# A change to a kernel

A Trainium2 kernel in raw Bass. Each change is traced through the code before it is run; then its result is given, and at the end why.

## The inputs

From the reference program:

~~~python
kernel_name = 'mk_perceiver_d2_seqx_r8_cfc1a9'
~~~

The reference program's inputs, by name, type and shape:

~~~text
x: float32 [2, 128, 256]
ctx_2048: float32 [2, 2048, 256]
mask_1xSxS2_ff0: float32 [1, 128, 2048]
L0_xattn_Wq: float32 [256, 2048]
L0_xattn_bq: float32 [2048]
L0_xattn_Wk: float32 [256, 512]
L0_xattn_bk: float32 [512]
L0_xattn_Wv: float32 [256, 512]
L0_xattn_bv: float32 [512]
L0_xattn_Wo: float32 [2048, 256]
L0_xattn_qn_w: float32 [128]
L0_xattn_kn_w: float32 [128]
L0_attn_w_qkv: float32 [768, 256]
L0_attn_w_swiglu: float32 [2048, 256]
L0_attn_w_out: float32 [256, 1024]
L0_ffn_router_w: float32 [256, 8]
L0_ffn_gate_w: float32 [8, 256, 256]
L0_ffn_up_w: float32 [8, 256, 256]
L0_ffn_down_w: float32 [8, 256, 256]
L0_ffn_shared_gate_w: float32 [256, 256]
L0_ffn_shared_up_w: float32 [256, 256]
L0_ffn_shared_down_w: float32 [256, 256]
L1_xattn_decay: float32 []
L1_xattn_W_in: float32 [256, 256]
L1_xattn_b_in: float32 [256]
L1_xattn_W_out: float32 [256, 256]
L1_xattn_b_out: float32 [256]
L1_xattn_gamma: float32 [256]
L1_xattn_beta: float32 [256]
L1_attn_q_kernel: float32 [256, 2048]
L1_attn_k_kernel: float32 [256, 512]
L1_attn_v_kernel: float32 [256, 512]
L1_attn_out_kernel: float32 [2048, 256]
L1_ffn_w_router: float32 [256, 32]
L1_ffn_corr_bias: float32 [32]
L1_ffn_gate_w: float32 [32, 256, 176]
L1_ffn_up_w: float32 [32, 256, 176]
L1_ffn_down_w: float32 [32, 176, 256]
L1_ffn_sh_gate_w: float32 [256, 352]
L1_ffn_sh_up_w: float32 [256, 352]
L1_ffn_sh_down_w: float32 [352, 256]
~~~

## The kernel

This version passes the check below. Parts that the changes do not touch are left out, as marked.

~~~python
from contextlib import ExitStack
import concourse.bass as bass
from concourse import mybir
from concourse.alu_op_type import AluOpType as ALU
F32 = mybir.dt.float32
F32R = mybir.dt.float32r
ACT = mybir.ActivationFunctionType
AX = mybir.AxisListType
P = 128
B = 2
D = 256
KD = D // P
NH, NKV = 16, 4
GH = NH // NKV
GW = GH * P
SE = 2048
NT = SE // P
NG = NKV * B
NC = SE // GW
FF = 1024
FB = FF // P
E0 = 8
E1, M1 = 32, 176
CH = 2
CW = CH * M1
IT = 8
NCH = IT // CH
BLOCKS = [(0, 2), (2, 5), (5, 8), (8, 11)]
SHW = 384
NB = IT * M1 // P
BIG = 3.0e38
SCALE = float(P) ** -0.5
KB = 1024
AT_CTX = 0
AT_S0 = 32 * KB
AT_S1 = 64 * KB
AT_V = 96 * KB
AT_QH = 128 * KB
AT_QL = 144 * KB
AT_MASK = 160 * KB
AT_K2 = 168 * KB
AT_M = 176 * KB
AT_SMALL = 186 * KB
SW = (0, 1, 3, 4)
def rope_at(u):
    return u + u // NKV + 1
def column(e):
    return bass.ds(e, 1) if not isinstance(e, int) else slice(e, e + 1)
def perceiver(nc, a, out, last_stage=6):
    ctx = ExitStack()
    base = (nc.sbuf_base + 31) // 32 * 32
    small = [AT_SMALL]
    def at(name, shape, offset, dtype=F32):
        n = 4
        for s in shape[1:]:
            n *= s
        assert base + offset + n <= nc.sbuf_usable_end, name
        return nc.alloc_sbuf_tensor_at(name, shape, dtype, offset=base + offset)
    def sb(name, *shape):
        t = at(name, [P, *shape], small[0])
        n = 4
        for s in shape:
            n *= s
        small[0] += (n + 31) // 32 * 32
        return t
    def sem(name):
        return ctx.enter_context(nc.semaphore(name))
    class Steps:
        def __init__(self, name):
            self.sem, self.n = sem(name), 0
        def __call__(self, ins):
            ins.then_inc(self.sem, 1)
            self.n += 1
            return self.n
    with ctx:
        ctxT = at("ctxT", [P, B, KD, SE], AT_CTX)
        S = at("S", [P, NT, GW], AT_S0)
# ... lines 78 to 80 left out
        KH, KL = ([at(f"{n}{i}", [P, SE], AT_S1 + (2 * i + j) * 8 * KB, F32R) for i in range(2)]
                  for j, n in enumerate(("KH", "KL")))
        wq = at("wq", [P, KD, NH * P], AT_S1 + 16 * KB)
        V = [at(f"V{i}", [P, NT, P], AT_V + 2 * i * 8 * KB) for i in range(2)]
        K = at("K", [P, SE], AT_V + 8 * KB)
# ... lines 86 to 88 left out
        QH = at("QH", [P, B, NKV, GW], AT_QH, F32R)
        QL = at("QL", [P, B, NKV, GW], AT_QL, F32R)
        OT = at("OT", [P, B, NKV, GW], AT_QH)
        maskT = at("maskT", [P, NT, P], AT_MASK)
        M = [at(f"M{i}", [P, GW], AT_M + i * 2 * KB) for i in range(2)]
# ... lines 94 to 106 left out
        hx = at("hx", [P, B, D], AT_MASK)
        yt = at("yt", [P, B, D], AT_MASK + 2 * KB)
# ... lines 109 to 148 left out
        def late(name, *shape):
            t = at(name, [P, *shape], late_at[0])
            n = 4
            for s in shape:
                n *= s
            late_at[0] += (n + 31) // 32 * 32
            assert late_at[0] <= AT_SMALL
            return t
# ... lines 157 to 173 left out
        xn = sb("xn", B, D)
        xnT = sb("xnT", KD, B * P)
        consts = sb("consts", 5, P)
        ident, tri, causal, cosT, sinT = (consts[:, i, :] for i in range(5))
        ones = sb("ones", P)
# ... lines 179 to 202 left out
        ps = [ctx.enter_context(nc.psum_tensor(f"ps{i}", [P, GW], F32)) for i in range(8)]
        SC = ps[0:3]
        PR = ps[3:5]
        QR = [ps[i] for i in (6, 7, 0, 1, 2, 3, 4, 6)]
        MISC, MB, PO = ps[5], ps[6], ps[7]
        in_x, in_consts, in_cols, in_bq, in_mask, in_bv = (
            sem(n) for n in ("in_x", "in_consts", "in_cols", "in_bq", "in_mask", "in_bv"))
        in_wq = [sem(f"in_wq{c}") for c in range(NKV)]
        in_wkv = sem("in_wkv")
        in_ctx = [[sem(f"in_ctx{b}{c}") for c in range(NC)] for b in range(B)]
        consts_set = sem("consts_set")
        var_ready, rstd_ready = sem("var_ready"), sem("rstd_ready")
        xn_ready, xT_done, xT_ready = sem("xn_ready"), sem("xT_done"), sem("xT_ready")
        q_done, q_biased, q_squared, q_summed = (sem(n) for n in ("q_done", "q_biased", "q_squared", "q_summed"))
        q_var, q_rstd, q_scaled = sem("q_var"), sem("q_rstd"), sem("q_scaled")
        qT_done, qT_ready = sem("qT_done"), sem("qT_ready")
        k_done, k_ready, v_done, v_ready = (sem(n) for n in ("k_done", "k_ready", "v_done", "v_ready"))
        kl_ready, ql_ready = sem("kl_ready"), sem("ql_ready")
        ksum_done, kvar_ready, krstd_ready = sem("ksum_done"), sem("kvar_ready"), sem("krstd_ready")
        s_done, s_ready, max_step = sem("s_done"), sem("s_ready"), sem("max_step")
        maxT_done, max_ready, mb_done = sem("maxT_done"), sem("max_ready"), sem("mb_done")
        sub_done, exp_done, psum_step = sem("sub_done"), sem("exp_done"), sem("psum_step")
# ... lines 225 to 251 left out
        guH_ready, guL_ready, dnH_ready, dnL_ready, xH_ready, xL_ready = (
            sem(n) for n in ("guH_ready", "guL_ready", "dnH_ready", "dnL_ready", "xH_ready", "xL_ready"))
# ... lines 254 to 259 left out
        def _(sp):
            sp.dma_start(x[:].rearrange("p b d -> p (b d)"), a["x"]).then_inc(in_x, 16)
            sp.dma_start(consts[:].rearrange("p b d -> p (b d)"), a["consts"]).then_inc(in_consts, 16)
            for c in range(NKV):
                sp.dma_start(wq[:, :, c * GW:(c + 1) * GW], a["wq"][:, :, c * GW:(c + 1) * GW]).then_inc(in_wq[c], 16)
            for c in range(NC):
                sp.dma_start(ctxT[:, 0, :, c * GW:(c + 1) * GW],
                             a["ctxT"][:, 0, :, c * GW:(c + 1) * GW]).then_inc(in_ctx[0][c], 16)
            sp.dma_start(maskT[:].rearrange("p t n -> p (t n)"), a["maskT"]).then_inc(in_mask, 16)
            for c in range(NC):
                sp.dma_start(ctxT[:, 1, :, c * GW:(c + 1) * GW],
                             a["ctxT"][:, 1, :, c * GW:(c + 1) * GW]).then_inc(in_ctx[1][c], 16)
            with sp.Fori(0, NKV - 1) as i:
                sp.wait_ge(ksum_done, 2 * i + 2)
                sp.dma_start(wkv[:], a["wkv"][:, i + 1, :]).then_inc(in_wkv, 16)
            sp.wait_ge(ksum_done, NG)
            sp.wait_ge(csum_ready, B * KD)
            sp.dma_start(wo[:].rearrange("p h d -> p (h d)"), a["wo"]).then_inc(in_wo, 16)
            sp.dma_start(wqkv[:].rearrange("p k n -> p (k n)"), a["wqkv"]).then_inc(in_w2, 16)
            sp.dma_start(wout[:].rearrange("p k n -> p (k n)"), a["wout"]).then_inc(in_w2, 16)
            sp.dma_start(win[:].rearrange("p k n -> p (k n)"), a["win"]).then_inc(in_lin, 16)
            sp.wait_ge(s_done, NG * NT)
            sp.dma_start(wlin[:].rearrange("p k n -> p (k n)"), a["wlin"]).then_inc(in_lin, 16)
            sp.dma_start(wsw[:].rearrange("p k n -> p (k n)"), a["wsw"]).then_inc(in_wsw, 16)
            sp.wait_ge(proj_done, 2)
            sp.dma_start(w0[:].rearrange("p e k n -> p (e k n)"), a["w0"]).then_inc(in_e0, 16)
            sp.dma_start(d0[:].rearrange("p e k n -> p (e k n)"), a["d0"]).then_inc(in_e0, 16)
            sp.wait_ge(proj_done, 4)
            sp.dma_start(wkv5[:].rearrange("p k n -> p (k n)"), a["wkv5"]).then_inc(in_kv5, 16)
            sp.dma_start(wq5[:].rearrange("p k n -> p (k n)"), a["wq5"]).then_inc(in_w5, 16)
            sp.dma_start(wo5[:].rearrange("p k n -> p (k n)"), a["wo5"]).then_inc(in_w5, 16)
            sp.wait_ge(proj_done, 6)
            sp.dma_start(gush[:].rearrange("p k n -> p (k n)"), a["gush"]).then_inc(in_sh, 16)
            sp.dma_start(dnsh[:].rearrange("p k n -> p (k n)"), a["downsh"]).then_inc(in_sh, 16)
            def load_chunk(c, turn):
                lo, hi = BLOCKS[c]
                sp.dma_start(gu1[c][:].rearrange("p k n -> p (k n)"),
                             a["gu1"].rearrange("p (i c) n -> p i c n", c=NCH)[:, turn, c, :]).then_inc(in_gu[c], 16)
                return (dn1[:, lo:hi, :], a["down1"].rearrange("p (i k) n -> p i k n", k=NB)[:, turn, lo:hi, :])
            for c in range(NCH):
                sp.dma_start(*load_chunk(c, 0)).then_inc(in_dn[c], 16)
            with sp.Fori(0, E1 // IT - 1) as i:
                for c in range(NCH):
                    sp.wait_ge(guL_ready, NCH * i + c + 2)
                    down = load_chunk(c, i + 1)
                    sp.wait_ge(dnL_ready, NCH * i + c + 2)
                    sp.dma_start(*down).then_inc(in_dn[c], 16)
            for b in range(B):
                sp.wait_ge(x_ready, b + 1)
                sp.dma_start(out[:, b * D:(b + 1) * D], x[:, b, :]).then_inc(out_stored, 16)
            sp.wait_ge(out_stored, 16 * B)
# ... lines 311 to 319 left out
            def rsqrt(dst, src, n):
                return nc.gpsimd.tensor_tensor(dst, src, halfneg[:, 0:n], ALU.pow)
# ... lines 322 to 325 left out
            def key_norms(g, b):
                pool.wait_ge(kvar_ready, g + 1)
                rsqrt(krstd[:, b, :], kvar[:, b, :], NT).then_inc(krstd_ready, 1)
            def sum_probs(g, b, tiles):
                for j in tiles:
                    pool.wait_ge(exp_done, g * NT + j + 1)
                    if j > 1:
                        pool.wait_ge(psum_step, g * (NT - 1) + j - 1)
                    nc.gpsimd.tensor_tensor(psums[b][:], S[:, 0, :] if j == 1 else psums[b][:],
                                            S[:, j, :], ALU.add).then_inc(psum_step, 1)
            def key_lows(g, b):
                for t in range(NC):
                    pool.wait_ge(k_ready, NC * g + t + 1)
                    chunk = slice(t * GW, (t + 1) * GW)
                    nc.gpsimd.tensor_tensor(KL[b][:, chunk], K[:, chunk], KH[b][:, chunk].bitcast(F32),
                                            ALU.subtract).then_inc(kl_ready, 1)
            def half(n, b, scores=True, keys=True):
                if keys:
                    key_lows(n + 2, b)
                if scores:
                    sum_probs(n + 1, 1 - b, range(1, 7))
                if keys:
                    key_norms(n + 2, b)
                if scores:
                    sum_probs(n + 1, 1 - b, range(7, NT))
# ... lines 351 to 357 left out
            def norms(requests):
                for n, width in requests:
                    pool.wait_ge(var_ready, n)
                    rsqrt(rstd[:, 0:width], var[:, 0:width], width).then_inc(rstd_ready, 1)
            def expert_low(e, par):
                pool.wait_ge(w0H_ready, e + 1)
                nc.gpsimd.tensor_tensor(w0L[par][:], w0[:, e], w0H[par][:].bitcast(F32),
                                        ALU.subtract).then_inc(w0L_ready, 1)
# ... lines 366 to 376 left out
            def gate_up_low(step, par, src, width):
                pool.wait_ge(guH_ready, step + 1)
                nc.gpsimd.tensor_tensor(guL[par][:, :, 0:width], src[:], guH[par][:, :, 0:width].bitcast(F32),
                                        ALU.subtract).then_inc(guL_ready, 1)
# ... lines 381 to 385 left out
        def _(act):
# ... lines 387 to 403 left out
            def key_chunk(g, b, t):
                act.wait_ge(k_done, NC * g + t + 1)
                if not isinstance(g, int) or g:
                    act.wait_ge(kl_ready, NC * (g - 1) + t + 1)
                nc.scalar.activation(K[:, t * GW:(t + 1) * GW], PR[t % 2][:], ACT.Identity, bias=bk)
                nc.scalar.activation(KH[b][:, t * GW:(t + 1) * GW], PR[t % 2][:], ACT.Identity, bias=bk)
                nc.scalar.activation(K2[:, t * GW:(t + 1) * GW], PR[t % 2][:], ACT.Square,
                                     bias=bk).then_inc(k_ready, 1)
            def value_chunk(g, b, t):
                act.wait_ge(v_done, NC * g + t + 1)
                nc.scalar.activation(V[b][:, 4 * t:4 * t + 4, :].rearrange("p t d -> p (t d)"), PR[t % 2][:],
                                     ACT.Copy).then_inc(v_ready, 1)
            def outputs(g, b, kvh):
                act.wait_ge(o_scaled, g + 1)
                nc.scalar.activation(OT[:, b, kvh, :], OT[:, b, kvh, :], ACT.Identity,
                                     bias=bv[:, column(kvh)]).then_inc(o_ready, 1)
            def exps(g, b, tiles):
                for j in tiles:
                    act.wait_ge(sub_done, g * NT + j + 1)
                    nc.scalar.activation(S[:, j, :], S[:, j, :], ACT.Exp).then_inc(exp_done, 1)
            def half(n, b, kvh, scores=True, pv=True, keys=True):
                after = [0, 0, 0, 0, 1, 3, 5, 7, NT]
                for t in range(2 * NC):
                    if keys:
                        (key_chunk if t < NC else value_chunk)(n + 2, b, t % NC)
                    if t == NC - 1 and pv:
                        outputs(n, b, kvh)
                    if scores:
                        exps(n + 1, 1 - b, range(after[t], after[t + 1]))
# ... lines 433 to 447 left out
            def silu_tables():
                nc.scalar.activation(warm[:], ones[:, 0:1], ACT.Silu)
# ... lines 450 to 464 left out
            for e in range(2):
                nc.scalar.activation(w0H[e][:], w0[:, e], ACT.Copy).then_inc(w0H_ready, 1)
                nc.scalar.activation(d0H[e][:], d0[:, e], ACT.Copy).then_inc(d0H_ready, 1)
            for f in range(FB):
                act.wait_ge(sw_done, f + 1)
# ... lines 470 to 472 left out
            def silu0(e, par, batches=range(B)):
                for b in batches:
                    act.wait_ge(gu0_done, B * e + b + 1)
                    nc.scalar.activation(sg0[:, par, b, :], ps[1 + 2 * par + b][:, 0:D], ACT.Silu,
                                         scale=sel0[:, b, column(e)]).then_inc(silu0_done, 1)
            def turned0(e):
                act.wait_ge(t0_done, e + 1)
                nc.scalar.activation(hT0H[:].rearrange("p k b t -> p (k b t)"), ps[5][:], ACT.Copy).then_inc(hT0_ready, 1)
            def gates_high(e, par):
                nc.scalar.activation(w0H[par][:], w0[:, e], ACT.Copy).then_inc(w0H_ready, 1)
            def down_high0(e, par):
                act.wait_ge(down0_done, e - 1)
                nc.scalar.activation(d0H[par][:], d0[:, e], ACT.Copy).then_inc(d0H_ready, 1)
            def step0(e, par, more=True, gates=True, downs=True):
                turned0(e)
                if more:
                    silu0(e + 1, 1 - par)
                if gates:
                    gates_high(e + 3, 1 - par)
                if downs:
                    down_high0(e + 2, par)
            act.wait_ge(max0_ready, 1)
            nc.scalar.activation(r0s[:], r0m[:, 0], ACT.Tanh, scale=0.5).then_inc(tanh0_ready, 1)
            silu0(0, 0)
            gates_high(2, 0)
            act.wait_ge(sel0_ready, 1)
            step0(0, 0)
            with act.Fori(0, 2) as i:
                step0(2 * i + 1, 1)
                step0(2 * i + 2, 0)
            step0(E0 - 3, 1)
# ... lines 504 to 507 left out
            def turned5(r, dst):
                act.wait_ge(t5_done, r + 1)
                nc.scalar.activation(dst, ps[2][:].rearrange("p (h t) -> p h t", h=GH), ACT.Copy).then_inc(t5_ready, 1)
            for s in range(B * NKV + 2):
                b, c = divmod(s, NKV)
                if s < B * NKV and c == 0:
                    act.wait_ge(p5_done, 6 * b + 2)
                    nc.scalar.activation(V5[:, b].rearrange("p g d -> p (g d)"), ps[1][:], ACT.Copy).then_inc(v5_ready, 1)
                u = s - 1
                if 0 <= u < B * NKV:
# ... lines 518 to 520 left out
                if 0 <= s - 2:
                    act.wait_ge(pT5_done, s - 1)
                    nc.scalar.activation(PT5[:].rearrange("p h t -> p (h t)"), ps[3][:], ACT.Copy).then_inc(pT5_ready, 1)
                    act.wait_ge(o5_done, s - 1)
                    nc.scalar.activation(OT5[:].rearrange("p h t -> p (h t)"), ps[5][:], ACT.Copy).then_inc(o5_ready, 1)
                if 0 <= u < B * NKV:
                    act.wait_ge(soft5, u + 1)
# ... lines 528 to 532 left out
            def silu6(step, width, batches=range(B)):
                for b in batches:
                    act.wait_ge(gu6_done, B * step + b + 1)
                    nc.scalar.activation(sg6[:, b, 0:width], ps[2 * b][:, 0:width], ACT.Silu).then_inc(silu6_done, 1)
            def turned6(step, n):
                for b in range(B):
                    act.wait_ge(t6_done, B * step + b + 1)
                    nc.scalar.activation(hTH[:, b, 0:n, :].rearrange("p k t -> p (k t)"), ps[4 + b][:, 0:n * P],
                                         ACT.Copy).then_inc(hTH_ready, 1)
            def gate_up_high(step, par, src, width):
                nc.scalar.activation(guH[par][:, :, 0:width], src[:], ACT.Copy).then_inc(guH_ready, 1)
            def down_high(step, par, src, n):
                nc.scalar.activation(dnH[par][:, 0:n], src, ACT.Copy).then_inc(dnH_ready, 1)
            def split_gate_up(step, c, turn):
                act.wait_ge(in_gu[c], 16 * (turn + 1))
                gate_up_high(step, (c + 1) % 2, gu1[c], 2 * CW)
            def split_down(step, c, turn, first=False):
                lo, hi = BLOCKS[c]
                act.wait_ge(in_dn[c], 16 * (turn + 1))
                if not first:
                    act.wait_ge(d6_done, step - 1)
                down_high(step, (c + 1) % 2, dn1[:, lo:hi], hi - lo)
            def step6(step, n, more=True, gu_next=None, dn_next=None):
                if more:
                    silu6(step + 1, CW, range(1))
                turned6(step, n)
                if more:
                    silu6(step + 1, CW, range(1, B))
                if gu_next:
                    split_gate_up(step + 3, *gu_next)
                if dn_next:
                    split_down(step + 2, *dn_next)
            def after(c, n, turn):
                return (c + n) % NCH, turn + (c + n) // NCH
            act.wait_ge(in_sh, 32)
            gate_up_high(0, 0, gush, 2 * SHW)
            split_gate_up(1, 0, 0)
            down_high(0, 0, dnsh[:], SHW // P)
            split_down(1, 0, 0, first=True)
            act.wait_ge(r1_done, 1)
            nc.scalar.activation(sc1[:, 0].rearrange("p b e -> p (b e)"), ps[4][:, 0:B * E1], ACT.Exp,
                                 scale=-1.0).then_inc(exp1_done, 1)
            silu_tables()
            silu6(0, SHW)
            split_gate_up(2, 1, 0)
            step6(0, SHW // P, gu_next=(2, 0), dn_next=(1, 0))
            with act.Fori(0, E1 // IT - 1) as i:
                for c in range(NCH):
                    step6(NCH * i + c + 1, BLOCKS[c][1] - BLOCKS[c][0], gu_next=after(c, 3, i), dn_next=after(c, 2, i))
# ... lines 582 to 586 left out
        def _(dve):
            def norm_stats(src, n):
                for b in range(B):
                    c = dve_step(nc.vector.bn_stats(stats[:, b, :], src[:, b, :]))
                dve.wait_ge(dve_step.sem, c)
                for b in range(B):
                    c = dve_step(nc.vector.bn_aggr(mv[:, b, :], stats[:, b, :]))
                dve.wait_ge(dve_step.sem, c)
                nc.vector.tensor_scalar(var[:, 0:B], mv[:, :, 1], 1e-5, None, ALU.add).then_inc(var_ready, 1)
                dve.wait_ge(rstd_ready, n)
            def normalise(dst, src, sem_, n):
                norm_stats(src, n)
                for b in range(B):
                    last = nc.vector.tensor_scalar(dst[:, b, :], src[:, b, :], mv[:, b, 0:1], rstd[:, b:b + 1],
                                                   ALU.subtract, ALU.mult)
                last.then_inc(sem_, 1)
            dve.wait_ge(in_x, 16)
            normalise(xn, x, xn_ready, 1)
            dve.wait_ge(xT_done, 1)
            nc.vector.tensor_copy(xnT[:].rearrange("p k n -> p (k n)"), SC[0][:]).then_inc(xT_ready, 1)
            dve.wait_ge(exp_dec, 1)
            dve.wait_ge(consts_set, 1)
            c = dve_step(nc.vector.tensor_scalar(sig[:, 1:2], sig[:, 0:1], 1.0, None, ALU.add))
            dve_step(nc.vector.tensor_tensor(qkn[:], cols[:, 0:1], cols[:, 1:2], ALU.mult))
            dve.wait_ge(dve_step.sem, c)
            c = dve_step(nc.vector.reciprocal(sig[:, 2:3], sig[:, 1:2]))
            dve.wait_ge(dve_step.sem, c)
            dve_step(nc.vector.tensor_scalar(qkn[:], qkn[:], SCALE, None, ALU.mult))
            c = dve_step(nc.vector.tensor_tensor_scan(cdec[:, ::-1], sig[:, 2:3].broadcast_to([P, SE]),
# ... lines 616 to 633 left out
            def context_sum(b):
                for t in range(NC):
                    dve.wait_ge(in_ctx[b][t], 16)
                for k in range(KD):
                    if b + k:
                        dve.wait_ge(csum_ready, b * KD + k)
                    nc.vector.tensor_tensor_reduce(cprod[:], ctxT[:, b, k, :], cdec[:], 1.0, 0.0, ALU.mult, ALU.add,
                                                   csum[:, k, b:b + 1]).then_inc(csum_ready, 1)
# ... lines 642 to 649 left out
            def key_vars(g, b):
                dve.wait_ge(ksum_done, g + 1)
                nc.vector.tensor_scalar(kvar[:, b, :], MISC[:, 0:NT], 1.0 / P, 1e-6, ALU.mult, ALU.add).then_inc(kvar_ready, 1)
            def running_max(g, b, j):
                dve.wait_ge(s_ready, g * NT + j + 1)
                if j > 1:
                    dve.wait_ge(max_step, g * (NT - 1) + j - 1)
                nc.vector.tensor_tensor(M[b][:], S[:, 0, :] if j == 1 else M[b][:], S[:, j, :],
                                        ALU.max).then_inc(max_step, 1)
# ... lines 659 to 672 left out
            def reduce_maxima(g):
                dve.wait_ge(maxT_done, g + 1)
                nc.vector.reduce_max(mq[:], MISC[:].rearrange("p (h k) -> p h k", h=GH), AX.X).then_inc(max_ready, 1)
            def reciprocals(g):
                dve.wait_ge(den_done, g + 1)
                nc.vector.reciprocal(rden[:], MB[:]).then_inc(rden_ready, 1)
            def outputs(g, b, kvh):
                dve.wait_ge(rden_ready, g + 1)
                nc.vector.tensor_tensor(OT[:, b, kvh, :], PO[:], rden[:], ALU.mult).then_inc(o_scaled, 1)
            def subtract_maxima(g, b, tiles):
                dve.wait_ge(mb_done, g + 1)
                for j in tiles:
                    nc.vector.tensor_tensor(S[:, j, :], S[:, j, :], MB[:], ALU.subtract).then_inc(sub_done, 1)
            def half(n, b, kvh, scores=True, pv=True, keys=True):
                if scores:
                    score_tiles(n + 1, 1 - b, not pv)
# ... lines 689 to 710 left out
            half(NG - 1, 1, NKV - 1, scores=False, keys=False)
            def add_to_x(n, bank=6):
                for b in range(B):
                    dve.wait_ge(proj_done, n + b)
                    last = nc.vector.tensor_tensor(x[:, b, :], x[:, b, :], ps[bank + b][:, 0:D], ALU.add)
                    if n == 9:
                        last.then_inc(x_ready, 1)
                if n < 9:
                    dve.wait_ge(dve_step.sem, dve_step(last))
            def copy_turned(n):
                dve.wait_ge(xT_done, n)
                nc.vector.tensor_copy(xnT[:].rearrange("p k n -> p (k n)"), ps[2][:]).then_inc(xT_ready, 1)
            def then(ins):
                dve.wait_ge(dve_step.sem, dve_step(ins))
            add_to_x(1, 0)
            for b in range(B):
                c = dve_step(nc.vector.bn_stats(stats[:, b, :], x[:, b, :]))
            dve.wait_ge(dve_step.sem, c)
            for b in range(B):
                c = dve_step(nc.vector.bn_aggr(mv[:, b, :], stats[:, b, :]))
            dve.wait_ge(dve_step.sem, c)
            then(nc.vector.tensor_scalar(var[:, 0:B], mv[:, :, 1], 1e-5, None, ALU.add))
            then(nc.vector.reciprocal(ssq[:, 0:B], var[:, 0:B]))
            then(nc.vector.tensor_tensor(ssq[:, B:2 * B], ssq[:, 0:B], mv[:, :, 1], ALU.mult))
            nc.vector.tensor_scalar(var[:, B:2 * B], ssq[:, B:2 * B], 1.1920929e-07, None, ALU.add).then_inc(var_ready, 1)
            dve.wait_ge(rstd_ready, 2)
            for b in range(B):
                c = dve_step(nc.vector.tensor_scalar(xn[:, b, :], x[:, b, :], mv[:, b, 0:1], rstd[:, b:b + 1],
                                                     ALU.subtract, ALU.mult))
            for b in range(B):
                dve.wait_ge(dve_step.sem, c - 1 + b)
                last = nc.vector.tensor_scalar(hx[:, b, :], xn[:, b, :], rstd[:, B + b:B + b + 1], None, ALU.mult)
            last.then_inc(xn_ready, 1)
            then(nc.vector.tensor_tensor(x[:], x[:], xn[:], ALU.add))
            copy_turned(2)
# ... lines 746 to 748 left out
            then(nc.vector.tensor_tensor(lin[:, 1], ps[7][:, 0:KD * B].rearrange("p (k b) -> p k b", b=B),
                                         lin[:, 0, :, 0:1].broadcast_to([P, KD, B]), ALU.add))
            nc.vector.tensor_scalar(lin[:, 2], lin[:, 1], 1.0 / SE, None, ALU.mult).then_inc(lin_ready, 1)
            dve.wait_ge(qk_squared, 2 * B)
            nc.vector.tensor_scalar(var[:, 0:4], ssq[:], 1.0 / D, 1.1920929e-07, ALU.mult, ALU.add).then_inc(var_ready, 1)
            dve.wait_ge(rstd_ready, 3)
            nc.vector.tensor_scalar(nrstd[:], rstd[:, 0:4], -1.0, None, ALU.mult).then_inc(nrstd_ready, 1)
            for b in range(B):
                dve.wait_ge(w_ready, b + 1)
# ... lines 758 to 768 left out
            for b in range(B):
                dve.wait_ge(dve_step.sem, c - 1 + b)
                last = nc.vector.tensor_tensor(yt[:, b, :], ps[5 + b][:, 0:D], yden[:, b, :], ALU.mult)
            last.then_inc(xn_ready, 1)
            copy_turned(3)
            def down_low0(e, par):
                dve.wait_ge(d0H_ready, e + 1)
                nc.vector.tensor_tensor(d0L[par][:], d0[:, e], d0H[par][:].bitcast(F32),
                                        ALU.subtract).then_inc(d0L_ready, 1)
            down_low0(0, 0)
            down_low0(1, 1)
            for f in range(FB):
                dve.wait_ge(sw_silu, f + 1)
                nc.vector.tensor_tensor(hsw[:, f, :], ps[SW[f % 4]][:, 0:D], ssw[:, f % 2, :], ALU.mult).then_inc(sw_ready, 1)
            dve.wait_ge(in_rows, 64)
            dve.wait_ge(lin_done, 2)
            nc.vector.tensor_tensor(summ[:], ps[7][:].rearrange("p (b d) -> p b d", b=B),
                                    rows[:, 0:1, :].broadcast_to([P, B, D]), ALU.add).then_inc(lin_ready, 1)
            add_to_x(3, 5)
            def normalise_x(n, nx):
                norm_stats(x, n)
                for b in range(B):
                    last = nc.vector.tensor_scalar(xn[:, b, :], x[:, b, :], mv[:, b, 0:1], rstd[:, b:b + 1],
                                                   ALU.subtract, ALU.mult)
                last.then_inc(xn_ready, 1)
                copy_turned(nx)
            def split_tokens(high, low, n):
                flat = lambda t: t[:].rearrange("p k n -> p (k n)")
                nc.vector.tensor_copy(flat(high), ps[2][:]).then_inc(xH_ready, 1)
                dve.wait_ge(xH_ready, n)
                nc.vector.tensor_tensor(flat(low), ps[2][:], flat(high).bitcast(F32), ALU.subtract).then_inc(xL_ready, 1)
            normalise_x(4, 4)
            split_tokens(x0H, x0L, 1)
            dve.wait_ge(r0_done, 1)
            lg = ps[0][:, 0:B * E0].rearrange("p (b e) -> p b e", b=B)
            nc.vector.reduce_max(r0m[:, 0], lg, AX.X).then_inc(max0_ready, 1)
            dve.wait_ge(max0_ready, 1)
            then(nc.vector.tensor_tensor(r0[:, 0], lg, r0m[:, 0].unsqueeze(2).broadcast_to([P, B, E0]), ALU.is_equal))
            then(nc.vector.tensor_tensor(r0[:, 1], r0[:, 0], order[:].unsqueeze(1).broadcast_to([P, B, E0]), ALU.mult))
            then(nc.vector.reduce_max(r0m[:, 2], r0[:, 1], AX.X))
            then(nc.vector.tensor_tensor(r0[:, 2], r0[:, 1], r0m[:, 2].unsqueeze(2).broadcast_to([P, B, E0]), ALU.is_equal))
# ... lines 810 to 814 left out
            def products0(e, par):
                for b in range(B):
                    dve.wait_ge(silu0_done, B * e + b + 1)
                    nc.vector.scalar_tensor_tensor(out=h0[:, par, b, :], in0=ps[1 + 2 * par + b][:, D:2 * D],
                                                   scalar=sel0[:, b, column(e)], in1=sg0[:, par, b, :],
                                                   op0=ALU.mult, op1=ALU.mult).then_inc(h0_ready, 1)
            def turned0(e):
                dve.wait_ge(hT0_ready, e + 1)
                nc.vector.tensor_tensor(hT0L[:].rearrange("p k b t -> p (k b t)"), ps[5][:],
                                        hT0H[:].rearrange("p k b t -> p (k b t)").bitcast(F32),
                                        ALU.subtract).then_inc(hT0L_ready, 1)
            def step0(e, par, downs=True):
                turned0(e)
                products0(e + 1, 1 - par)
                if downs:
                    down_low0(e + 2, par)
# ... lines 831 to 837 left out
            add_to_x(5)
            def scan_stats(src):
                for b in range(B):
                    c = dve_step(nc.vector.bn_stats(stats[:, b, :], src[:, b, :]))
                dve.wait_ge(dve_step.sem, c)
                for b in range(B):
                    c = dve_step(nc.vector.bn_aggr(mv[:, b, :], stats[:, b, :]))
                dve.wait_ge(dve_step.sem, c)
                nc.vector.tensor_scalar(var[:, 0:B], mv[:, :, 1], 1e-5, None, ALU.add).then_inc(var_ready, 1)
            scan_stats(x)
            nc.vector.tensor_tensor(xn[:], x[:], rows[:, 2:3, :].broadcast_to([P, B, D]), ALU.add)
# ... lines 849 to 864 left out
            def rotate(r, m):
                dve.wait_ge(p5_done, m + 1)
                src = ps[m % 2][:].rearrange("p (h d) -> p h d", h=GH)
                nc.vector.tensor_tensor(rc[:, r % 2], src, cosT.unsqueeze(1).broadcast_to([P, GH, P]), ALU.mult)
                for lo, hi in ((0, P // 2), (P // 2, P)):
                    last = nc.vector.tensor_tensor(rs[:, r % 2, :, lo:hi], src[:, :, P // 2 - lo:P - lo],
                                                   sinT[:, lo:hi].unsqueeze(1).broadcast_to([P, GH, P // 2]), ALU.mult)
                last.then_inc(rope_mul, 1)
                dve.wait_ge(rope_mul, r + 1)
                if r >= 2:
                    dve.wait_ge(t5_done, r - 1)
                nc.vector.tensor_tensor(rope[:, r % 2], rc[:, r % 2], rs[:, r % 2], ALU.add).then_inc(rope_ready, 1)
# ... lines 877 to 897 left out
                                            ALU.mult).then_inc(soft5, 1)
            add_to_x(7)
            def down_low(step, par, src, n):
                dve.wait_ge(dnH_ready, step + 1)
                nc.vector.tensor_tensor(dnL[par][:, 0:n], src, dnH[par][:, 0:n].bitcast(F32),
                                        ALU.subtract).then_inc(dnL_ready, 1)
            def split_down(step, c):
                lo, hi = BLOCKS[c]
                down_low(step, (c + 1) % 2, dn1[:, lo:hi], hi - lo)
            normalise_x(8, 6)
            split_tokens(xH, xL, 2)
            down_low(0, 0, dnsh[:], SHW // P)
            split_down(1, 0)
            dve.wait_ge(exp1_done, 1)
            then(nc.vector.tensor_scalar(sc1[:, 0], sc1[:, 0], 1.0, None, ALU.add))
            then(nc.vector.reciprocal(sc1[:, 1], sc1[:, 0]))
            then(nc.vector.tensor_tensor(sc1[:, 2], sc1[:, 1], bias1[:].unsqueeze(1).broadcast_to([P, B, E1]), ALU.add))
            four = sc1[:, 2].rearrange("p b (g f) -> p (b g) f", f=4)
            nc.vector.tensor_tensor(pair1[:, 0], four[:, :, 0:2], four[:, :, 2:4], ALU.max)
# ... lines 917 to 954 left out
            def turned6(step, n):
                for b in range(B):
                    dve.wait_ge(hTH_ready, B * step + b + 1)
                    nc.vector.tensor_tensor(hTL[:, b, 0:n, :].rearrange("p k t -> p (k t)"), ps[4 + b][:, 0:n * P],
                                            hTH[:, b, 0:n, :].rearrange("p k t -> p (k t)").bitcast(F32),
                                            ALU.subtract).then_inc(hTL_ready, 1)
            def step6(step, n, e, dn_next=None):
                if e:
                    products6(step + 1, e, range(1))
                turned6(step, n)
                if e:
                    products6(step + 1, e, range(1, B))
                if dn_next is not None:
                    split_down(step + 2, dn_next)
# ... lines 969 to 973 left out
                    step6(NCH * i + c + 1, BLOCKS[c][1] - BLOCKS[c][0], ((c + 1) % NCH, IT * i + CH * (c + 1)),
                          (c + 2) % NCH)
            for c in range(NCH):
                step6(E1 // CH - NCH + c + 1, BLOCKS[c][1] - BLOCKS[c][0],
                      (c + 1, E1 - IT + CH * (c + 1)) if c < NCH - 1 else None, c + 2 if c + 2 < NCH else None)
            add_to_x(9)
        @block.tensor
        def _(pe):
            mm, tr = nc.tensor.matmul, nc.tensor.transpose
            def transpose_tokens(dst):
                for k in range(KD):
                    for b in range(B):
                        last = tr(dst[:, (k * B + b) * P:(k * B + b + 1) * P], xn[:, b, k * P:(k + 1) * P], ident)
                last.then_inc(xT_done, 1)
            pe.wait_ge(in_consts, 16)
            pe.wait_ge(xn_ready, 1)
            transpose_tokens(SC[0])
            pe.wait_ge(xT_ready, 1)
            for u in range(B * NKV):
                pe.wait_ge(in_wq[u // B], 16)
                if u >= 2:
                    pe.wait_ge(q_biased, u - 1)
                for k in range(KD):
                    last = mm(SC[1 + u % 2][:], xnT[:, k, u % B * P:(u % B + 1) * P],
                              wq[:, k, u // B * GW:(u // B + 1) * GW], start=(k == 0), stop=(k == KD - 1))
                last.then_inc(q_done, 1)
            def key_chunks(g, b, kvh, chunks, first=False):
# ... lines 1001 to 1028 left out
            def score_tile(g, b, kvh, j):
                if j == 0:
                    pe.wait_ge(kl_ready, NC * (g + 1))
                if j >= 3:
                    pe.wait_ge(s_ready, g * NT + j - 2)
                keys = slice(j * P, (j + 1) * P)
                mm(SC[j % 3][:], KH[b][:, keys], QH[:, b, kvh, :], start=True, stop=False)
                mm(SC[j % 3][:], KH[b][:, keys], QL[:, b, kvh, :], start=False, stop=False)
                mm(SC[j % 3][:], KL[b][:, keys], QH[:, b, kvh, :], start=False, stop=True).then_inc(s_done, 1)
            def value_tile(g, b, j):
                pe.wait_ge(exp_done, g * NT + j + 1)
                if j == 0 and (not isinstance(g, int) or g):
                    pe.wait_ge(o_scaled, g)
                mm(PO[:], V[b][:, j, :], S[:, j, :], start=(j == 0), stop=(j == NT - 1))
            def transpose_maxima(g, b):
                pe.wait_ge(max_step, (g + 1) * (NT - 1))
                for h in range(GH):
                    last = tr(MISC[:, h * P:(h + 1) * P], M[b][:, h * P:(h + 1) * P], ident)
                last.then_inc(maxT_done, 1)
            def spread_maxima(g):
                pe.wait_ge(max_ready, g + 1)
                if not isinstance(g, int) or g:
                    pe.wait_ge(rden_ready, g)
                for h in range(GH):
                    last = mm(MB[:, h * P:(h + 1) * P], mq[:, h:h + 1].broadcast_to([P, P]), ident, start=True, stop=True)
                last.then_inc(mb_done, 1)
            def denominators(g, b):
                pe.wait_ge(psum_step, (g + 1) * (NT - 1))
                mm(MB[:], ones[:], psums[b][:], start=True, stop=True).then_inc(den_done, 1)
            def half(n, b, kvh, scores=True, pv=True, keys=True):
                for j in range(NT):
                    if pv:
# ... lines 1061 to 1099 left out
            def project_heads(b, heads):
                for h in heads:
                    last = mm(ps[b][:, 0:D], OT[:, b, h // GH, h % GH * P:(h % GH + 1) * P], wo[:, h, :],
                              start=(h == 0), stop=(h == NH - 1), skip_group_check=True)
                return last
# ... lines 1105 to 1107 left out
            for b in range(B):
                project_heads(b, range(0, NH // 2))
            half(NG - 1, 1, NKV - 1, scores=False, keys=False)
            for b in range(B):
                project_heads(b, range(NH // 2, NH - GH))
            pe.wait_ge(o_ready, NG - 1)
            project_heads(0, range(NH - GH, NH)).then_inc(proj_done, 1)
            pe.wait_ge(o_ready, NG)
            project_heads(1, range(NH - GH, NH)).then_inc(proj_done, 1)
            def turn(src, n):
                pe.wait_ge(xn_ready, n)
                for k in range(KD):
                    for b in range(B):
                        last = tr(ps[2][:, (k * B + b) * P:(k * B + b + 1) * P], src[:, b, k * P:(k + 1) * P], ident)
                last.then_inc(xT_done, 1)
                pe.wait_ge(xT_ready, n)
            def over_tokens(dst, b, weights):
                for k in range(KD):
                    last = mm(dst, xnT[:, k, b * P:(b + 1) * P], weights[:, k, :], start=(k == 0), stop=(k == KD - 1))
                return last
            turn(hx, 2)
            pe.wait_ge(in_w2, 32)
            for b in range(B):
                over_tokens(ps[b][:], b, wqkv[:, :, 0:2 * D]).then_inc(qkv_done, 1)
                over_tokens(ps[3 + b][:, 0:D], b, wqkv[:, :, 2 * D:3 * D]).then_inc(qkv_done, 1)
            pe.wait_ge(in_lin, 32)
            pe.wait_ge(csum_ready, B * KD)
            for m in range(KD):
                for k in range(KD):
                    last = mm(ps[7][:, m * B:(m + 1) * B], win[:, k, m * P:(m + 1) * P], csum[:, k, :],
                              start=(k == 0), stop=(k == KD - 1))
            last.then_inc(lin_done, 1)
            for b in range(B):
                pe.wait_ge(wv_ready, b + 1)
                mm(ps[5 + b][:], tri, ww[:, b, :], start=True, stop=True).then_inc(cum_done, 1)
            pe.wait_ge(lin_ready, 1)
            for b in range(B):
                for k in range(KD):
                    last = mm(ps[7][:, b * D:(b + 1) * D], lin[:, 2, k, b:b + 1].broadcast_to([P, P]), wlin[:, k, :],
                              start=(k == 0), stop=(k == KD - 1))
            last.then_inc(lin_done, 1)
            turn(yt, 3)
            pe.wait_ge(in_wsw, 16)
            def swiglu_out(f):
                pe.wait_ge(sw_ready, f + 1)
                for b in range(B):
                    last = mm(ps[5 + b][:, 0:D], hsw[:, f, b * P:(b + 1) * P], wout[:, f, :],
                              start=(f == 0), stop=(f == FB - 1))
                    if f == FB - 1:
                        last.then_inc(proj_done, 1)
            for f in range(FB):
                if f >= 4:
                    pe.wait_ge(sw_ready, f - 3)
                for i in range(2):
                    for k in range(KD):
                        last = mm(ps[SW[f % 4]][:, i * D:(i + 1) * D], wsw[:, k, i * FF + f * P:i * FF + (f + 1) * P],
                                  xnT[:, k, :], start=(k == 0), stop=(k == KD - 1))
                last.then_inc(sw_done, 1)
                if f >= 2:
                    swiglu_out(f - 2)
            swiglu_out(FB - 2)
            swiglu_out(FB - 1)
            turn(xn, 4)
            pe.wait_ge(in_rows, 64)
            for b in range(B):
                last = over_tokens(ps[0][:, b * E0:(b + 1) * E0], b, router0)
            last.then_inc(r0_done, 1)
            def product3(dst, pairs, start, stop):
                for k, (lH, lL, rH, rL) in enumerate(pairs):
                    mm(dst, lH, rH, start=(start and k == 0), stop=False, skip_group_check=True)
                    mm(dst, lH, rL, start=False, stop=False, skip_group_check=True)
                    last = mm(dst, lL, rH, start=False, stop=(stop and k == len(pairs) - 1), skip_group_check=True)
                return last
            def gate_up0(e, par):
                pe.wait_ge(w0L_ready, e + 1)
                for b in range(B):
                    tokens = slice(b * P, (b + 1) * P)
                    product3(ps[1 + 2 * par + b][:],
                             [(x0H[:, k, tokens], x0L[:, k, tokens], w0H[par][:, k], w0L[par][:, k])
                              for k in range(KD)], True, True).then_inc(gu0_done, 1)
            def step0(e, par, first=False, more=True):
                pe.wait_ge(h0_ready, B * (e + 1))
                for k in range(KD):
                    for b in range(B):
                        last = tr(ps[5][:, (k * B + b) * P:(k * B + b + 1) * P], h0[:, par, b, k * P:(k + 1) * P], ident)
                last.then_inc(t0_done, 1)
                if more:
                    gate_up0(e + 1, 1 - par)
                pe.wait_ge(hT0L_ready, e + 1)
                pe.wait_ge(d0L_ready, e + 1)
                for b in range(B):
                    last = product3(ps[6 + b][:, 0:D], [(hT0H[:, k, b], hT0L[:, k, b], d0H[par][:, k], d0L[par][:, k])
                                                        for k in range(KD)], first, not more)
                    if not more:
                        last.then_inc(proj_done, 1)
                if more:
                    last.then_inc(down0_done, 1)
            pe.wait_ge(xL_ready, 1)
            gate_up0(0, 0)
            step0(0, 0, first=True)
            with pe.Fori(0, 3) as i:
                step0(2 * i + 1, 1)
                step0(2 * i + 2, 0)
            step0(E0 - 1, 1)
            step0(E0, 0, more=False)
            turn(xn, 5)
            pe.wait_ge(in_kv5, 16)
            def project5(m, weights):
                if m >= 2:
                    b, c = divmod(m - 2, 6)
                    if c == 1:
                        pe.wait_ge(v5_ready, b + 1)
                    else:
                        pe.wait_ge(rope_mul, b * (NKV + 1) + (c if c == 0 else c - 1) + 1)
                over_tokens(ps[m % 2][:], m // 6, weights).then_inc(p5_done, 1)
            def turn5(r):
                pe.wait_ge(rope_ready, r + 1)
                if r:
                    pe.wait_ge(t5_ready, r)
                for h in range(GH):
                    last = tr(ps[2][:, h * P:(h + 1) * P], rope[:, r % 2, h, :], ident)
                last.then_inc(t5_done, 1)
            for s in range(B * NKV + 3):
# ... lines 1231 to 1267 left out
                    last.then_inc(s5_done, 1)
                u = s - 2
                if 0 <= u < B * NKV:
                    pe.wait_ge(pT5_ready, u + 1)
                    pe.wait_ge(v5_ready, u // NKV + 1)
                    if u:
                        pe.wait_ge(o5_ready, u)
                    mm(ps[5][:], V5[:, u // NKV, u % NKV, :], PT5[:].rearrange("p h t -> p (h t)"), start=True,
                       stop=True).then_inc(o5_done, 1)
            turn(xn, 6)
            for b in range(B):
                last = over_tokens(ps[4][:, b * E1:(b + 1) * E1], b, router1)
            last.then_inc(r1_done, 1)
            def gate_up6(step, b, par, width, first=False):
                if b == 0:
                    pe.wait_ge(guL_ready, step + 1)
                if not first:
                    pe.wait_ge(h6_ready, B * (step - 1) + b + 1)
                tokens = slice(b * P, (b + 1) * P)
                for i in range(2):
                    part = slice(i * width, (i + 1) * width)
                    last = product3(ps[2 * b + i][:, 0:width],
                                    [(xH[:, k, tokens], xL[:, k, tokens], guH[par][:, k, part], guL[par][:, k, part])
                                     for k in range(KD)], True, True)
                last.then_inc(gu6_done, 1)
            def step6(step, par, blocks, more=True, first=False):
                if more:
                    gate_up6(step + 1, 0, 1 - par, CW)
# ... lines 1296 to 1322 left out
def _blocks(w):
    k, n = w.shape
    return w.reshape(k // P, P, n).transpose(1, 0, 2)
def _constants():
    import numpy as np
    i = np.arange(P)
    ident = np.eye(P, dtype=np.float32)
    tri = (i[:, None] <= i[None, :]).astype(np.float32)
    causal = np.where(i[None, :] <= i[:, None], 0.0, -1e30).astype(np.float32)
    fraction = np.arange(0, P, 2, dtype=np.float32) / np.float32(P)
    angle = i[:, None].astype(np.float32) / (np.float32(10000.0) ** fraction)[None, :]
    cos, sin = np.cos(angle), np.sin(angle)
    return np.stack([ident, tri, causal, np.concatenate([cos, cos], 1), np.concatenate([-sin, sin], 1)], 1)
# ... lines 1336 to 1382 left out
def kernel(**inputs):
    import numpy as np
    import concourse.bacc as bacc
    from concourse.bass_utils import run_bass_kernel_spmd
    arrays = {f"in_{n}": v for n, v in _layout({k: np.asarray(v) for k, v in inputs.items()}).items()}
    nc = bacc.Bacc("TRN2", target_bir_lowering=False, num_devices=1)
    aps = {n[3:]: nc.dram_tensor(n, v.shape, mybir.dt.from_np(v.dtype), kind="ExternalInput").ap()
           for n, v in arrays.items()}
    out = nc.dram_tensor("out_x", (P, B * D), F32, kind="ExternalOutput").ap()
    perceiver(nc, aps, out)
    r = run_bass_kernel_spmd(nc, [arrays], core_ids=[0])
    return r.results[0]["out_x"].reshape(P, B, D).transpose(1, 0, 2)
~~~

## The check

Each version is built for the chip and then run in the instruction-level simulator with its race detector on. The run must end, and the outputs must be finite and agree with the reference within bounds. A version can fail by a data race, a semaphore race, a deadlock, NaN or inf, wrong values, a read of memory that it has not written, or a refusal by the build. The simulator fills memory that was never written with NaN and refuses most reads of bytes that still belong to an earlier tile.

## Change 1, to the kernel above

~~~diff
--- before.py
+++ after.py
@@ -212,7 +212,8 @@
         in_ctx = [[sem(f"in_ctx{b}{c}") for c in range(NC)] for b in range(B)]
         consts_set = sem("consts_set")
         var_ready, rstd_ready = sem("var_ready"), sem("rstd_ready")
-        xn_ready, xT_done, xT_ready = sem("xn_ready"), sem("xT_done"), sem("xT_ready")
+        xn_ready, xT_done = sem("xn_ready"), sem("xT_done")
+        xT_ready = [sem(f"xT_ready{i}") for i in range(6)]
         q_done, q_biased, q_squared, q_summed = (sem(n) for n in ("q_done", "q_biased", "q_squared", "q_summed"))
         q_var, q_rstd, q_scaled = sem("q_var"), sem("q_rstd"), sem("q_scaled")
         qT_done, qT_ready = sem("qT_done"), sem("qT_ready")
@@ -491,6 +492,10 @@
                     gates_high(e + 3, 1 - par)
                 if downs:
                     down_high0(e + 2, par)
+            def copy_turned(n):
+                act.wait_ge(xT_done, n)
+                nc.scalar.activation(xnT[:].rearrange("p k n -> p (k n)"), ps[2][:], ACT.Copy).then_inc(xT_ready[n - 1], 1)
+            copy_turned(4)
             act.wait_ge(max0_ready, 1)
             nc.scalar.activation(r0s[:], r0m[:, 0], ACT.Tanh, scale=0.5).then_inc(tanh0_ready, 1)
             silu0(0, 0)
@@ -569,6 +574,7 @@
             split_gate_up(1, 0, 0)
             down_high(0, 0, dnsh[:], SHW // P)
             split_down(1, 0, 0, first=True)
+            copy_turned(6)
             act.wait_ge(r1_done, 1)
             nc.scalar.activation(sc1[:, 0].rearrange("p b e -> p (b e)"), ps[4][:, 0:B * E1], ACT.Exp,
                                  scale=-1.0).then_inc(exp1_done, 1)
@@ -603,7 +609,7 @@
             dve.wait_ge(in_x, 16)
             normalise(xn, x, xn_ready, 1)
             dve.wait_ge(xT_done, 1)
-            nc.vector.tensor_copy(xnT[:].rearrange("p k n -> p (k n)"), SC[0][:]).then_inc(xT_ready, 1)
+            nc.vector.tensor_copy(xnT[:].rearrange("p k n -> p (k n)"), SC[0][:]).then_inc(xT_ready[0], 1)
             dve.wait_ge(exp_dec, 1)
             dve.wait_ge(consts_set, 1)
             c = dve_step(nc.vector.tensor_scalar(sig[:, 1:2], sig[:, 0:1], 1.0, None, ALU.add))
@@ -719,7 +725,7 @@
                     dve.wait_ge(dve_step.sem, dve_step(last))
             def copy_turned(n):
                 dve.wait_ge(xT_done, n)
-                nc.vector.tensor_copy(xnT[:].rearrange("p k n -> p (k n)"), ps[2][:]).then_inc(xT_ready, 1)
+                nc.vector.tensor_copy(xnT[:].rearrange("p k n -> p (k n)"), ps[2][:]).then_inc(xT_ready[n - 1], 1)
             def then(ins):
                 dve.wait_ge(dve_step.sem, dve_step(ins))
             add_to_x(1, 0)
@@ -785,19 +791,21 @@
             nc.vector.tensor_tensor(summ[:], ps[7][:].rearrange("p (b d) -> p b d", b=B),
                                     rows[:, 0:1, :].broadcast_to([P, B, D]), ALU.add).then_inc(lin_ready, 1)
             add_to_x(3, 5)
-            def normalise_x(n, nx):
+            def normalise_x(n, copy=None):
                 norm_stats(x, n)
                 for b in range(B):
                     last = nc.vector.tensor_scalar(xn[:, b, :], x[:, b, :], mv[:, b, 0:1], rstd[:, b:b + 1],
                                                    ALU.subtract, ALU.mult)
                 last.then_inc(xn_ready, 1)
-                copy_turned(nx)
+                if copy:
+                    copy_turned(copy)
             def split_tokens(high, low, n):
                 flat = lambda t: t[:].rearrange("p k n -> p (k n)")
+                dve.wait_ge(xT_done, 2 * n + 2)
                 nc.vector.tensor_copy(flat(high), ps[2][:]).then_inc(xH_ready, 1)
                 dve.wait_ge(xH_ready, n)
                 nc.vector.tensor_tensor(flat(low), ps[2][:], flat(high).bitcast(F32), ALU.subtract).then_inc(xL_ready, 1)
-            normalise_x(4, 4)
+            normalise_x(4)
             split_tokens(x0H, x0L, 1)
             dve.wait_ge(r0_done, 1)
             lg = ps[0][:, 0:B * E0].rearrange("p (b e) -> p b e", b=B)
@@ -904,7 +912,7 @@
             def split_down(step, c):
                 lo, hi = BLOCKS[c]
                 down_low(step, (c + 1) % 2, dn1[:, lo:hi], hi - lo)
-            normalise_x(8, 6)
+            normalise_x(8)
             split_tokens(xH, xL, 2)
             down_low(0, 0, dnsh[:], SHW // P)
             split_down(1, 0)
@@ -988,7 +996,7 @@
             pe.wait_ge(in_consts, 16)
             pe.wait_ge(xn_ready, 1)
             transpose_tokens(SC[0])
-            pe.wait_ge(xT_ready, 1)
+            pe.wait_ge(xT_ready[0], 1)
             for u in range(B * NKV):
                 pe.wait_ge(in_wq[u // B], 16)
                 if u >= 2:
@@ -1120,7 +1128,7 @@
                     for b in range(B):
                         last = tr(ps[2][:, (k * B + b) * P:(k * B + b + 1) * P], src[:, b, k * P:(k + 1) * P], ident)
                 last.then_inc(xT_done, 1)
-                pe.wait_ge(xT_ready, n)
+                pe.wait_ge(xT_ready[n - 1], 1)
             def over_tokens(dst, b, weights):
                 for k in range(KD):
                     last = mm(dst, xnT[:, k, b * P:(b + 1) * P], weights[:, k, :], start=(k == 0), stop=(k == KD - 1))
~~~

### Trace

1. The diff, hunk by hunk.
- `xT_ready` becomes six semaphores `xT_ready0..5`, five more than before.
- ScalarE gains its own `copy_turned(n)` (`ps[2]` to `xnT`, increments `xT_ready[n - 1]`), called with 4 before the `max0_ready` wait.
- ScalarE calls `copy_turned(6)` before the `r1_done` wait.
- The first VectorE copy increments `xT_ready[0]`.
- VectorE's `copy_turned` increments `xT_ready[n - 1]`.
- `normalise_x(n, copy=None)` copies only on request; `split_tokens` gains `dve.wait_ge(xT_done, 2 * n + 2)`; the call is now `normalise_x(4)`.
- The second call is `normalise_x(8)`.
- TensorE waits on `xT_ready[0]`.
- `turn` waits on `xT_ready[n - 1]` for 1.

2. Semaphore counts. `turn(src, n)` runs with n = 2, 3, 4, 5, 6, and `transpose_tokens` is the first increment of `xT_done`. Each `turn` adds one to `xT_done`, so the values are 1 through 6. `xT_ready[0]` comes from the `SC[0]` copy, [1] and [2] from VectorE `copy_turned(2)` and `(3)`, [3] from ScalarE, and [5] from ScalarE. Index 4 belongs to `turn(xn, 5)`; its VectorE copy is in lines left out (849 to 864), where a call to the redefined `copy_turned(5)` gives index 4. Each wait for 1 then has exactly one increment, so two engines never share one of these counters. The new wait in `split_tokens` gives 4 for n = 1 and 6 for n = 2, the right turns. The core has 256 semaphores, of which some are reserved; the total cannot be formed from the printed lines, and growth is five.

3. Could ScalarE block on `copy_turned(4)` and starve its own producer? `xT_done` 4 needs `xn_ready` 4, which needs `add_to_x(3, 5)` and thus `proj_done` 3 and 4 from the swiglu loop. That loop needs the ScalarE silus from `for f in range(FB)`, which stand ahead of `copy_turned(4)`. `rstd_ready` 4 comes from the pool engine. VectorE's `down_low0(0, 0)` and `(1, 1)` need `d0H_ready` 2, also issued earlier by ScalarE. The chain runs forward only. After it, TensorE passes `xT_ready[3]`, runs the router and raises `r0_done`; VectorE raises `max0_ready`; ScalarE goes on.

4. The same for `copy_turned(6)`. `xT_done` 6 needs VectorE's `normalise_x(8)`, after `add_to_x(7)` and `proj_done` 7 and 8. ScalarE's stage-5 loop has been issued in full by then. The four splits ahead of the copy wait on `in_sh`, `in_gu[0]` and `in_dn[0]`, which are DMA completions; the sync queue's first `load_chunk` calls wait on nothing past `proj_done` 6. No cycle shows.

5. Who reads and writes `xnT` around the ScalarE copy? For n = 4, the earlier readers are the swiglu matmuls on `xnT[:, k, :]`. Matmuls start and complete in program order, so the increment on the last transpose of turn 4 implies those reads are over. The prior VectorE write was consumed under `xT_ready[2]`. The next write (turn 5) waits for `xT_done` 5, which follows the router reads on TensorE. For n = 6 the readers were stage-5 projections ahead of the turn. `xnT` is ordered.

6. Does anything overwrite `ps[2]` while the split still reads it? After turn 4, TensorE writes `ps[0]`, then `pe.wait_ge(xL_ready, 1)` stands before `gate_up0(0, 0)`, which writes `ps[1]` and `ps[2]`. The split's two reads finish before that, and the ScalarE read finishes before `xT_ready[3]`. After turn 6 the router writes `ps[4]`; the wait on `xL_ready` 2 lies in lines left out. The diff does not alter it, and the ScalarE read itself is covered by `xT_ready[5]`.

7. `xn` reuse: without the VectorE copy, could VectorE overwrite `xn` during the transposes? The split's wait on `xT_done` takes over that duty. It closes at the first line of the split.

8. Operands: ScalarE may read PSUM and write SBUF, fp32 both ways. `ACT.Copy` on a full 512-column bank is the form already used for `hT0H`. Legal, with the same values.

9. Which accesses of bank `ps[2]` can now meet? After `last.then_inc(xT_done, 1)` of turn 4, two engines are released by the same value. ScalarE: `act.wait_ge(xT_done, 4)`, then an activation reading all of `ps[2]`. VectorE: `dve.wait_ge(xT_done, 4)`, then `tensor_copy(flat(high), ps[2][:])`, then after `xH_ready` 1 a `tensor_tensor` that reads `ps[2]` again. Is there an edge between the two engines? VectorE's split waits on `xT_done` and `xH_ready` only; neither comes from ScalarE. Before its copy, ScalarE waits on nothing VectorE raises after the transpose. Before the change both reads sat on the VectorE queue, one behind the other.

10. Are two reads harmless? Neither changes data, so a byte-level hazard is absent. The Trainium skill's PSUM page, however, states that ScalarE-read with VectorE-read on one bank and quadrant raises `PSUM_COLLISION`, and that colliding reads mostly return wrong data. Both reads cover 128 partitions and all 512 columns, so all four quadrants coincide. ScalarE has only its `d0H`, `w0H` and silu work ahead, finished before the swiglu projection ends, so it is already parked on the wait and the overlap is practically certain.

11. Does the kernel otherwise keep these engines apart? `turned0` on VectorE waits for `hT0_ready`, `turned6` for `hTH_ready`, and `products0` for `silu0_done`. Those waits also carry data, but each orders ScalarE's access of the shared bank before VectorE's. The new pair is the printed exception, and turn 6 repeats it: `copy_turned(6)` against `split_tokens(xH, xL, 2)`.

12. Weighing. Semaphore counts, deadlock, `xnT` and bank reuse close, apart from what rests on left-out lines (the turn 5 copy, the wait on `xL_ready` 2). What remains is the unordered pair on bank `ps[2]` at turn 4, met first, then again at turn 6. The forecast is a PSUM bank conflict between ScalarE and VectorE; the residual doubt is whether the detector counts two reads as a conflict.

Verdict before the run: it fails with a data race (chance of passing: 27 in 100).

### Result

The version failed with a data race.

~~~text
PsumBankConflict: PSUM bank conflict (core 0): Activation READ(ps2) and the earlier DVE READ(ps2) both use PSUM bank 2, partitions 0-31, and nothing orders them: the earlier instruction is DVE instruction #509 and engine Activation is only synchronized with DVE instructions through #508.
Prior Instruction I-2510 : DVE TensorCopy wait:S[xT_done]>=4 out=[dt.float32r@x0H_104_set:[[512, 128], [1, 512]]] in=[dt.float32@ps2_set:[[512, 128], [1, 512]]]  update:S[xH_ready]++1
[cut]
~~~

## Trying a fix

Step 9 found it. The message sets the Activation read of `ps2` against DVE #509, the `TensorCopy` into `x0H` waiting on `xT_done` >= 4; synchronization reaches only #508. `split_tokens` needs the ScalarE copy's completion, `xT_ready[3]`, and `xT_ready[5]` at turn 6, the same slip.

~~~diff
--- before.py
+++ after.py
@@ -802,5 +802,5 @@
             def split_tokens(high, low, n):
                 flat = lambda t: t[:].rearrange("p k n -> p (k n)")
-                dve.wait_ge(xT_done, 2 * n + 2)
+                dve.wait_ge(xT_ready[2 * n + 1], 1)
                 nc.vector.tensor_copy(flat(high), ps[2][:]).then_inc(xH_ready, 1)
                 dve.wait_ge(xH_ready, n)
~~~

Index `2 * n + 1` gives 3 and 5, each raised once by ScalarE after its read of `ps[2]`, so both VectorE reads follow it at both turns. `xn` stays guarded, because that copy itself waits on `xT_done`. ScalarE needs nothing from the split before either copy on printed lines, so no cycle appears. The main doubts are the left-out wait that protects bank 2 after turn 6, and the left-out turn 5 copy; neither is altered here. Chance of passing: 90 in 100.

The patched version passed the check.

The pass confirms the order on `ps[2]` at turn 4. At turn 6 it shows that nothing failed there either, though no run reported that pair alone. The patch cures the fault: `xnT` is still copied by ScalarE, and only the overlap of that copy with the split's reads is given up. The try names its doubts about left-out lines openly. No further place to mend shows in the printed lines, and the patched version was not run on a chip.

## Why change 1 failed

The rule is in the message, which objects to two unordered reads of one bank and quadrant. The Trainium skill's PSUM page agrees: a ScalarE read against a VectorE read is a collision, although neither writes. A chip would be harmed when the reads overlap (not run). Before the change the copy to `xnT` and both split reads stood on VectorE's queue, and that queue kept them apart.

The trace in hindsight. The forecast was right, and by the reported cause. Step 9 decided it by setting the two `xT_done` 4 waits side by side and finding no edge; step 10 supplied the read-read rule. The closing doubt, "whether the detector counts two reads as a conflict", is settled: it does. Step 2's account of turn 5 rested on left-out lines (the call of `copy_turned(5)`), and step 6 left the wait on `xL_ready` 2 open for the same reason. The "practically certain" overlap in step 10 is an estimate no run shows. The second pair, named in step 11, was not reached by the message; the patched version orders it with the same line.

To carry over. When a PSUM read moves from one engine to another, list every access that another engine makes to that bank, whichever semaphore releases it, and find what orders the two: even ScalarE and VectorE reads of one bank and quadrant need an order even though neither writes.
